# A change to a kernel

A Trainium2 kernel in raw Bass. Each change is traced through the code before it is run; then its result is given, and at the end why.

## The inputs

From the reference program:

~~~python
kernel_name = 'mk_recurrent_d2_jaxref_r8_2af2d1'
~~~

The reference program's inputs, by name, type and shape:

~~~text
L0_attn_x: float32 [8, 512, 128]
L0_attn_Wq: float32 [128, 128]
L0_attn_bq: float32 [128]
L0_attn_Wk: float32 [128, 128]
L0_attn_bk: float32 [128]
L0_attn_Wv: float32 [128, 128]
L0_attn_bv: float32 [128]
L0_attn_Wp: float32 [128, 128]
L0_attn_bp: float32 [128]
L0_ffn_gate_w: float32 [128, 8]
L0_ffn_w_gate: float32 [8, 128, 256]
L0_ffn_w_up: float32 [8, 128, 256]
L0_ffn_w_down: float32 [8, 256, 128]
L0_ffn_ws_gate: float32 [128, 256]
L0_ffn_ws_up: float32 [128, 256]
L0_ffn_ws_down: float32 [256, 128]
L1_attn_Wq: float32 [256, 128]
L1_attn_Wk: float32 [256, 128]
L1_attn_Wv: float32 [128, 128]
L1_attn_Wo: float32 [128, 128]
L1_ffn_cn_w1: float32 [128, 128]
L1_ffn_cn_b1: float32 [128]
L1_ffn_cn_w2: float32 [128, 64]
L1_ffn_cn_b2: float32 [64]
L1_ffn_cn_w3: float32 [64, 32]
L1_ffn_cn_b3: float32 [32]
L1_ffn_cn_w4: float32 [32, 1]
L1_ffn_cn_b4: float32 [1]
L1_ffn_gc_w1: float32 [128, 64]
L1_ffn_gc_b1: float32 [64]
L1_ffn_gc_w2: float32 [64, 32]
L1_ffn_gc_b2: float32 [32]
L1_ffn_gc_w3: float32 [32, 1]
L1_ffn_gc_b3: float32 [1]
L1_ffn_adaptive_range: float32 [1]
~~~

## The kernel

This version passes the check below. Parts that the changes do not touch are left out, as marked.

~~~python
from contextlib import ExitStack
import numpy as np
import concourse.bass as bass
from concourse import mybir
F32 = mybir.dt.float32
BF16 = mybir.dt.bfloat16
U32 = mybir.dt.uint32
ALU = mybir.AluOpType
ACT = mybir.ActivationFunctionType
AX_X = mybir.AxisListType.X
P = 128
C = 128
B, T = 8, 512
TT = T // P
NT = B * TT
H, DH = 16, 8
DQ1 = 16
# ... lines 18 to 22 left out
PAIRS = ((0, 0), (0, 1), (1, 0), (1, 1), (0, 2), (2, 0))
# ... lines 24 to 28 left out
def wait(engine, semaphore, count):
    if isinstance(count, int) and count <= 0:
        return
    engine.wait_ge(semaphore, count)
# ... lines 33 to 53 left out
def build_program(nc, io):
    with ExitStack() as whole:
        def keep(name, shape, dt=F32):
            return whole.enter_context(nc.sbuf_tensor(name, shape, dt))
        S = {}
# ... lines 59 to 70 left out
        S["wT"] = keep("wT", [C, 4 * C])
# ... lines 72 to 86 left out
def prepare_weights(nc, io, S):
    names = ("Wq", "Wk", "Wv", "Wp")
    with ExitStack() as ctx:
        def sb(name, shape, dt=F32):
            return ctx.enter_context(nc.sbuf_tensor(name, shape, dt))
# ... lines 92 to 113 left out
        def _(sp):
# ... lines 115 to 129 left out
            for n, name in enumerate(("Wq", "Wk")):
                for k in range(2):
                    src = io["L1_attn_" + name][k * P:(k + 1) * P, :].rearrange("(h d) c -> d h c", d=DQ1)
# ... lines 133 to 137 left out
        def _(act):
# ... lines 139 to 144 left out
            act.activation(S["wT"][:, :], S["misc"][:, :], ACT.Copy).then_inc(copied, 1)
# ... lines 146 to 172 left out
        def sb(name, shape, dt=F32):
            return ctx.enter_context(nc.sbuf_tensor(f"{tag}_{name}", shape, dt))
# ... lines 175 to 250 left out
def attention0(nc, io, S):
    scale = DH ** -0.5
    with ExitStack() as ctx:
        def sb(name, shape, dt=F32):
            return ctx.enter_context(nc.sbuf_tensor("a0_" + name, shape, dt))
# ... lines 256 to 258 left out
        full = [sb(f"full{i}", [P, T]) for i in range(2)]
        rest = [sb(f"rest{i}", [P, T]) for i in range(2)]
        parts = [sb(f"parts{i}", [P, 3, T], BF16) for i in range(2)]
# ... lines 262 to 266 left out
        nmax = [sb(f"nmax{i}", [P, P]) for i in range(2)]
        nrest = sb("nrest", [STRIP, P])
        nparts = sb("nparts", [STRIP, 3, P], BF16)
        rden = sb("rden", [P, 2, H])
        yn = sb("yn", [P, TT, C])
        yT = sb("yT", [C, T])
        so = sb("so", [P, TT, C])
        cleared = sem("cleared")
        onesset = sem("ones_set")
        xs_in = sem("xs_in")
        q_mm, k_mm, v_mm = sem("q_mm"), sem("k_mm"), sem("v_mm")
        qk_read = sem("qk_read")
        rested = sem("rested")
        second = sem("second")
        split = sem("split")
        stack_a, stack_b = sem("stack_a"), sem("stack_b")
        v_read = sem("v_read")
        max_mm, max_red = sem("max_mm"), sem("max_red")
        nm_mm = sem("nm_mm")
        n0, n1, n2 = sem("n0"), sem("n1"), sem("n2")
        ns_done = sem("ns_done")
        mrows = sem("mrows")
        s_mm, exped = sem("s_mm"), sem("exped")
        av_mm, o_read = sem("av_mm"), sem("o_read")
        c_mm, rec, yn_done = sem("c_mm"), sem("rec"), sem("yn_done")
        yt_mm, yt_read = sem("yt_mm"), sem("yt_read")
        pr_mm, so_done, so_out = sem("pr_mm"), sem("so_done"), sem("so_out")
        bank, quad, av, misc = S["bank"], S["quad"], S["av"], S["misc"]
        wT = S["wT"]
        block = ctx.enter_context(nc.Block())
        STACK = 16 * 2 * len(PAIRS)
        @block.sync
        def _(sp):
            def known(value):
                return value if isinstance(value, int) else sp.snap(sp.to_reg(value))
            def load_xs(b, par, col):
                col = known(col)
                mine, used = known(16 * b), known(b - 1)
                wait(sp, xs_in, mine)
                wait(sp, v_mm, used)
                sp.dma_start(xs[par][:, :], S["xnT"][:, bass.ds(col, T)]).then_inc(xs_in, 16)
            def stack(b, par, half):
                done = stack_b if half else stack_a
                split_now, scores_now, before = known(2 * b + 2), known(64 * (b - 2) + 32 * (half + 1)), known(STACK * b)
                wait(sp, done, before)
                wait(sp, split, split_now)
                wait(sp, s_mm, scores_now)
                rows = slice(64 * half, 64 * half + 64)
                heads = slice(8 * half, 8 * half + 8)
                for n, (i, j) in enumerate(PAIRS):
                    for op, (dst, part) in enumerate(((qs, i), (ks, j))):
                        src = parts[op][rows, part, :]
                        sp.dma_start(dst[par][DH * n:DH * (n + 1), heads, :], src).then_inc(done, 16)
            def max_rows(b, par, half):
                split_now, before = known(2 * b + half + 1), known(48 * (2 * b + half))
                wait(sp, mrows, before)
                wait(sp, ns_done, split_now)
                for i in range(3):
                    sp.dma_start(qs[par][KROWS + i:KROWS + i + 1, 8 * half:8 * half + 8, :],
                                 nparts[:, i, :]).then_inc(mrows, 16)
            def store_s(b, tile0):
                tile0, summed, before = known(tile0), known(b + 1), known(16 * b)
                wait(sp, so_out, before)
# ... lines 330 to 338 stand in the diff
                    stack(i + 2, par, 0)
                if n <= 6:
                    max_rows(i + 1, 1 - par, 0)
                if n <= 5:
                    stack(i + 2, par, 1)
            sp.wait_ge(cleared, 3)
            sp.wait_ge(onesset, 1)
            load_xs(0, 0, 0)
            load_xs(1, 1, T)
            for b in range(2):
                stack(b, b, 0)
                stack(b, b, 1)
            max_rows(0, 0, 0)
            main(0, 0, 0)
            main(1, 1, 1)
            with sp.Fori(1, 3) as j:
                main(j * 2, 0, 2)
                main(j * 2 + 1, 1, 3)
            main(6, 0, 6)
            main(7, 1, 7)
            store_s(7, 7 * TT)
            sp.wait_ge(so_out, 16 * B)
        @block.gpsimd
        def _(pool):
            pool.memset(qs[0][:, :, :].bitcast(U32), 0).then_inc(cleared, 1)
            pool.memset(ks[0][:, :, :].bitcast(U32), 0).then_inc(cleared, 1)
            pool.memset(qs[1][:, :, :].bitcast(U32), 0).then_inc(cleared, 1)
            def split_one(b, op):
                f, r, pt = full[op], rest[op], parts[op]
                wait(pool, qk_read, 2 * b + op + 1)
                pool.tensor_tensor(r[:, :], f[:, :], pt[:, 0, :], ALU.subtract).then_inc(rested, 1)
                pool.tensor_tensor(pt[:, 1, :], f[:, :], pt[:, 0, :], ALU.subtract).then_inc(second, 1)
                wait(pool, rested, 2 * b + op + 1)
                wait(pool, second, 2 * b + op + 1)
                pool.tensor_tensor(pt[:, 2, :], r[:, :], pt[:, 1, :], ALU.subtract).then_inc(split, 1)
            for b in range(2):
                for op in range(2):
                    split_one(b, op)
            for i in range(2):
                for op in range(2):
                    split_one(i + 2, op)
            with pool.Fori(1, 3) as j:
                for n in range(2):
                    for op in range(2):
                        split_one(j * 2 + n + 2, op)
        @block.tensor
        def _(pe):
            def q_k(b, par, op):
                if op == 0:
                    wait(pe, xs_in, 16 * (b + 1))
                pe.matmul(misc[:, :], wT[:, op * C:(op + 1) * C], xs[par][:, :], start=True, stop=True)\
                  .then_inc(k_mm if op else q_mm, 1)
            def values(b, par):
                for t in range(TT):
                    last = pe.matmul(misc[:, t * P:(t + 1) * P], xs[par][:, t * P:(t + 1) * P], wT[:, 2 * C:3 * C],
                                     start=True, stop=True)
                last.then_inc(v_mm, 1)
            def max_tile(b, par, u):
                h, qt = u // TT, u % TT
                if u == 0:
                    wait(pe, stack_a, STACK * (b + 1))
                if u == 32:
                    wait(pe, stack_b, STACK * (b + 1))
# ... lines 402 to 407 left out
            def max_turn(b, half):
                wait(pe, max_red, 32 * b + 16 * (half + 1))
                pe.transpose(misc[:, 0:P], nmax[half][:, :], S["ident"]).then_inc(nm_mm, 1)
# ... lines 411 to 440 left out
            def turn_y(b):
                wait(pe, yn_done, 2 * b + 2)
                for t in range(TT):
                    last = pe.transpose(misc[:, t * P:(t + 1) * P], yn[:, t, :], S["ident"])
                last.then_inc(yt_mm, 1)
            def project(b):
                wait(pe, yt_read, b + 1)
                for t in range(TT):
                    last = pe.matmul(misc[:, t * P:(t + 1) * P], yT[:, t * P:(t + 1) * P], wT[:, 3 * C:4 * C],
# ... lines 450 to 461 left out
            def main(i, par, n):
                for t in range(STEPS):
                    for j in range(GH):
                        score(i, par, t, j)
                        if n <= 6:
                            max_tile(i + 1, 1 - par, 4 * t + j)
                    if t >= 1:
                        weigh(i, par, t - 1)
                    elif n >= 1:
                        weigh(i - 1, 1 - par, STEPS - 1)
                    if t == 1:
                        wait(pe, so_done, i - 1)
                        wait(pe, ns_done, 2 * i + 1)
                        max_turn(i, 1)
                    if t == 2 and n <= 5:
                        wait(pe, ns_done, 2 * i + 2)
                        q_k(i + 2, par, 0)
                    if t == 3 and n <= 5:
                        wait(pe, qk_read, 2 * i + 5)
                        q_k(i + 2, par, 1)
                    if t == 4 and n <= 6:
                        wait(pe, qk_read, 2 * i + 6) if n <= 5 else wait(pe, ns_done, 2 * i + 2)
                        values(i + 1, 1 - par)
                    if 5 <= t <= 8 and n >= 1:
                        if t == 5:
                            wait(pe, v_read, i + 2) if n <= 6 else wait(pe, ns_done, 2 * i + 2)
                        finish_step(i - 1, 1 - par, t - 5, n)
                    if t == 9 and n <= 6:
                        wait(pe, so_done, i) if n >= 1 else wait(pe, v_read, i + 2)
                        max_turn(i + 1, 0)
# ... lines 492 to 499 left out
            values(0, 0)
# ... lines 501 to 506 left out
            with pe.Fori(1, 3) as j:
# ... lines 508 to 512 left out
            pe.wait_ge(so_done, 7)
# ... lines 514 to 516 left out
        def _(act):
            def read_qk(b, op):
                wait(act, k_mm if op else q_mm, b + 1)
                wait(act, stack_b, STACK * b)
                wait(act, split, 2 * b - 1 + op)
                act.activation(full[op][:, :], misc[:, :], ACT.Identity, bias=S["bqk"][:, op:op + 1])
                act.activation(parts[op][:, 0, :], misc[:, :], ACT.Identity, bias=S["bqk"][:, op:op + 1])\
# ... lines 524 to 535 left out
            def read_yT(b):
                wait(act, yt_mm, b + 1)
                wait(act, pr_mm, b)
                act.activation(yT[:, :], misc[:, :], ACT.Copy).then_inc(yt_read, 1)
            def main(i, par, n):
                for t in range(STEPS):
                    exps(i, t)
                    if t == 0 and n >= 1:
                        read_o(i - 1, 1 - par, NG - 1)
                    if t > 0 and t % TT == 0:
                        read_o(i, par, t // TT - 1)
                    if t == 2 and n <= 5:
                        read_qk(i + 2, 0)
                    if t == 3 and n <= 5:
                        read_qk(i + 2, 1)
                    if t == 7 and n >= 1:
                        read_yT(i - 1)
# ... lines 553 to 557 left out
            with act.Fori(1, 3) as j:
# ... lines 559 to 565 left out
        def _(dve):
# ... lines 567 to 582 left out
            def maxima(b, w):
                half = w // 16
                if w % 16 == 0:
                    wait(dve, nm_mm, 2 * b - 1 + half)
                wait(dve, max_mm, 32 * b + w + 1)
                dve.tensor_reduce(nmax[half][:, 2 * (w % 16):2 * (w % 16) + 2], quad[:, 2 * (w % 2):2 * (w % 2) + 2, :],
                                  AX_X, ALU.max, negate=True).then_inc(max_red, 1)
            def split_max(b, half):
                c = 2 * b + half + 1
# ... lines 592 to 600 left out
            def divide(b, pair):
# ... lines 602 to 606 left out
                if pair == 0:
                    wait(dve, yt_mm, b)
                dve.tensor_tensor(yn[:, 2 * pair:2 * pair + 2, :].rearrange("p k (h d) -> p k h d", d=DH),
                                  m[:, :, 0:C].rearrange("p k (h d) -> p k h d", d=DH),
                                  rden[:, :, :, None].broadcast_to([P, 2, H, DH]), ALU.mult).then_inc(yn_done, 1)
            def read_s(b):
                wait(dve, pr_mm, b + 1)
                wait(dve, so_out, 16 * b)
                dve.tensor_tensor(so[:, :, :], misc[:, :].rearrange("p (t c) -> p t c", t=TT),
                                  S["bp"][:, None, :].broadcast_to([P, TT, C]), ALU.add).then_inc(so_done, 1)
            def main(i, par, n):
                for t in range(STEPS):
                    if n <= 6:
                        maxima(i + 1, 2 * t)
                        maxima(i + 1, 2 * t + 1)
                    if t == 1:
                        split_max(i, 1)
                    if t == 4 and n <= 6:
                        read_v(i + 1, 1 - par)
                    if t in (5, 6) and n >= 1:
                        divide(i - 1, t - 5)
                    if t == 8 and n >= 1:
                        read_s(i - 1)
                    if t == 9 and n <= 6:
                        split_max(i + 1, 0)
# ... lines 632 to 637 left out
            with dve.Fori(1, 3) as j:
# ... lines 639 to 648 left out
        def sb(name, shape, dt=F32):
            return ctx.enter_context(nc.sbuf_tensor("r_" + name, shape, dt))
# ... lines 651 to 653 left out
        top = sb("top", [P, NT])
# ... lines 655 to 721 left out
def moe(nc, io, S):
    E = EXPERTS
    UNITS = CHUNKS * (E + 1)
    with ExitStack() as ctx:
        def sb(name, shape, dt=F32):
            return ctx.enter_context(nc.sbuf_tensor("m_" + name, shape, dt))
# ... lines 728 to 740 left out
        prod = sb("prod", [P, TT, C])
# ... lines 742 to 755 left out
        def _(sp):
# ... lines 757 to 772 left out
            def store(b, par):
                tile0, before, done = known(b * TT), known(16 * b), known(b + 1)
                wait(sp, x_out, before)
                wait(sp, x_done, done)
# ... lines 777 to 784 left out
            with sp.Fori(0, B // 2 - 1) as j:
# ... lines 786 to 792 left out
        def _(pe):
# ... lines 794 to 832 left out
            with pe.Fori(1, B // 2) as j:
# ... lines 834 to 836 left out
        def _(act):
# ... lines 838 to 847 left out
            with act.Fori(1, B // 2) as j:
# ... lines 849 to 851 left out
        def _(dve):
# ... lines 853 to 856 left out
            def finish(b, par):
                wait(dve, out_silu, b + 1)
                dve.tensor_tensor(prod[:, :, :], gated[:, :, :], st[par][:, :, :], ALU.mult).then_inc(prod_done, 1)
                wait(dve, prod_done, b + 1)
                wait(dve, x_out, 16 * (b - 1))
                dve.tensor_tensor(xo[par][:, :, :], prod[:, :, :], xt[par][:, :, :], ALU.add).then_inc(x_done, 1)
# ... lines 863 to 874 left out
            with dve.Fori(1, B // 2) as j:
                for par in range(2):
                    sequence(j * 2 + par, par)
def coupling(nc, io, S):
    CYCLES = 3
    D2, D3 = C // 2, C // 4
    with ExitStack() as ctx:
        def sb(name, shape, dt=F32):
            return ctx.enter_context(nc.sbuf_tensor("c_" + name, shape, dt))
# ... lines 884 to 889 left out
        half = sb("half", [P, 4])
# ... lines 891 to 897 left out
        g1, g2, gt, base = sb("g1", [P, B]), sb("g2", [P, B]), sb("gt", [P, B]), sb("base", [P, B])
# ... lines 899 to 913 left out
        def _(sp):
            n = 0
            for dst, name, rows in ((w1, "cn_w1", C), (w2, "cn_w2", C), (w3, "cn_w3", D2), (w4, "cn_w4", D3),
# ... lines 917 to 919 left out
                sp.dma_start(dst[0:rows, :], io["L1_ffn_" + name]).then_inc(loaded, 16)
# ... lines 921 to 938 left out
        def _(pe):
# ... lines 940 to 974 left out
            with pe.Fori(1, CYCLES) as c:
# ... lines 976 to 986 left out
        def _(act):
# ... lines 988 to 993 left out
            act.activation(gt[:, :], misc[:, 32:32 + B], ACT.Tanh, bias=half[:, 1:2], scale=0.5).then_inc(g_act, 1)
            act.wait_ge(prepared, 1)
            def layer(s, n, t):
# ... lines 997 to 1000 left out
                elif s == 1:
                    wait(act, mm[2], n)
                    act.activation(h2[0:D2, :], quad[0:D2, 0, :], ACT.Gelu, bias=bias[0:D2, B2:B2 + 1]).then_inc(lay[1], 1)
                elif s == 2:
                    wait(act, mm[3], n)
                    act.activation(h3[0:D3, :], quad[0:D3, 1, :], ACT.Gelu, bias=bias[0:D3, B3:B3 + 1]).then_inc(lay[2], 1)
                else:
                    wait(act, coupled, n)
                    act.activation(tf[:, :], quad[:, 2, :], ACT.Tanh, bias=half[:, 0:1], scale=0.5).then_inc(lay[3], 1)
            def cycle(c, first):
                for k in range(B):
                    for s in range(4):
                        if not (first and k < s):
                            layer(s, c * B + k - s, item(k - s))
            cycle(0, True)
            with act.Fori(1, CYCLES) as c:
                cycle(c, False)
            for k in range(3):
                for s in range(k + 1, 4):
                    layer(s, CYCLES * B + k - s, item(k - s))
            for t in range(B):
                act.wait_ge(updated, (CYCLES - 1) * B + t + 1)
                wait(act, turned, t - 1)
                act.activation(gate[t % 2][:, :], out[:, cols(t)], ACT.Silu).then_inc(gated, 1)
        @block.vector
        def _(dve):
            for t in range(B):
                last = dve.tensor_reduce(means[:, t:t + 1], S["xnT"][:, cols(t)], AX_X, ALU.add)
            last.then_inc(g_vec, 1)
            dve.wait_ge(g_vec, 1)
            dve.tensor_scalar(context[:, :], means[:, :], 1.0 / T, None, ALU.mult).then_inc(g_vec, 1)
            dve.wait_ge(loaded, LOADED)
            dve.tensor_scalar(half[:, 0:1], bias[:, B4:B4 + 1], 0.5, None, ALU.mult)
            dve.tensor_scalar(half[:, 1:2], bias[:, G3:G3 + 1], 0.5, None, ALU.mult)
            dve.tensor_scalar(half[:, 2:3], bias[:, AR:AR + 1], 0.3, None, ALU.mult)
            dve.tensor_scalar(half[:, 3:4], bias[:, AR:AR + 1], 0.7, None, ALU.mult).then_inc(g_vec, 1)
            dve.wait_ge(g_vec, 3)
            dve.wait_ge(g_act, 3)
            dve.tensor_scalar(base[:, :], gt[:, :], half[:, 3:4], 0.1, ALU.mult, ALU.add).then_inc(g_vec, 1)
            dve.wait_ge(g_vec, 4)
            def update(n, t):
                wait(dve, lay[3], n + 1)
                wait(dve, delta_done, n)
                dve.tensor_scalar(coup[:, :], tf[:, :], half[:, 2:3], base[:, t:t + 1], ALU.mult, ALU.add).then_inc(coupled, 1)
                wait(dve, coupled, n + 1)
                wait(dve, twisted, n + 1)
                wait(dve, updated, n)
                dve.tensor_tensor(delta[:, :], coup[:, :], quad[:, 3, :], ALU.mult).then_inc(delta_done, 1)
                wait(dve, delta_done, n + 1)
                dve.tensor_tensor(out[:, cols(t)], out[:, cols(t)], delta[:, :], ALU.add).then_inc(updated, 1)
            for t in range(B):
                update(t, t)
            with dve.Fori(1, CYCLES) as c:
                for t in range(B):
                    update(c * B + t, t)
            for t in range(B):
                dve.wait_ge(turned, t + 1)
                dve.tensor_copy(S["s"][:, TT * t:TT * (t + 1), :], bank[t % 2][:, :].rearrange("p (m c) -> p m c", m=TT))\
                   .then_inc(stored, 1)
def attention1(nc, io, S):
    with ExitStack() as ctx:
        def sb(name, shape, dt=F32):
            return ctx.enter_context(nc.sbuf_tensor("a1_" + name, shape, dt))
        def sem(name):
            return ctx.enter_context(nc.semaphore("a1_" + name))
# ... lines 1066 to 1072 stand in the diff
        vext = [sb(f"vext{i}", [P, TT, NCOMP]) for i in range(2)]
        probs = sb("probs", [P, 8, T])
        osb = [sb(f"osb{i}", [P, NG, T]) for i in range(2)]
        den = sb("den", [P, 2, H])
        rden = sb("rden", [P, 2, H])
        yn = sb("yn", [P, TT, C])
        yT = sb("yT", [C, T])
        xg = sb("xg", [P, 2, TT, C])
        prod = sb("prod", [P, TT, C])
        so = sb("so", [P, TT, C])
        zeroed, filled = sem("zeroed"), sem("filled")
        xs_in, xg_in = sem("xs_in"), sem("xg_in")
        qk_mm, qk_read, qk_cast = sem("qk_mm"), sem("qk_read"), sem("qk_cast")
        rested, second, split = sem("rested"), sem("second"), sem("split")
        stack_a, stack_b = sem("stack_a"), sem("stack_b")
        v_mm, v_read = sem("v_mm"), sem("v_read")
        s_mm, squared, masked = sem("s_mm"), sem("squared"), sem("masked")
        av_mm, o_read = sem("av_mm"), sem("o_read")
        c_mm, floored, rec, yn_done = sem("c_mm"), sem("floored"), sem("rec"), sem("yn_done")
        yt_mm, yt_read = sem("yt_mm"), sem("yt_read")
        pr_mm, prod_done, so_done, so_out = sem("pr_mm"), sem("prod_done"), sem("so_done"), sem("so_out")
        quad, av, misc = S["quad"], S["av"], S["bank"][0]
        misc2 = S["bank"][1]
        block = ctx.enter_context(nc.Block())
        STACK = 16 * 2 * len(PAIRS)
        @block.sync
        def _(sp):
            def known(value):
                return value if isinstance(value, int) else sp.snap(sp.to_reg(value))
            def load_xs(b, par):
                col, mine, used, projected = known(b * T), known(16 * b), known(b - 1), known(4 * (b - 1))
                wait(sp, xs_in, mine)
                wait(sp, qk_mm, projected)
                wait(sp, v_mm, used)
                sp.dma_start(xs[par][:, :], S["xnT"][:, bass.ds(col, T)]).then_inc(xs_in, 16)
            def load_xg(b):
                tile0, mine, used = known(b * TT), known(32 * b), known(b)
                wait(sp, xg_in, mine)
                wait(sp, so_done, used)
                sp.dma_start(xg[:, 0], S["x"][:, bass.ds(tile0, TT), :]).then_inc(xg_in, 16)
                sp.dma_start(xg[:, 1], S["s"][:, bass.ds(tile0, TT), :]).then_inc(xg_in, 16)
            def stack(b, par, half):
                done = stack_b if half else stack_a
                split_now, scores_now, before = known(4 * b + 2 + 2 * half), known(64 * (b - 2) + 32 * (half + 1)), known(STACK * b)
                wait(sp, done, before)
                wait(sp, split, split_now)
                wait(sp, s_mm, scores_now)
# ... lines 1120 to 1126 stand in the diff
                wait(sp, so_done, summed)
                sp.dma_start(io["out"].rearrange("b (t p) c -> p b t c", p=P)[:, bass.ds(row, 1), :, :],
# ... lines 1129 to 1160 stand in the diff
                wait(pool, rested, c + 1)
                wait(pool, second, c + 1)
# ... lines 1163 to 1173 stand in the diff
                half, op = k // 2, k % 2
                if k == 0:
                    wait(pe, xs_in, 16 * (b + 1))
                w = S["wk1T"] if op else S["wq1T"]
                wait(pe, qk_read, 4 * b + k)
                pe.matmul(misc2[:, :], w[:, half * P:(half + 1) * P], xs[par][:, :], start=True, stop=True).then_inc(qk_mm, 1)
            def values(b, par):
                for t in range(TT):
                    last = pe.matmul(misc[:, t * P:(t + 1) * P], xs[par][:, t * P:(t + 1) * P], S["wv1T"],
                                     start=True, stop=True)
                last.then_inc(v_mm, 1)
            def score(b, par, t, j):
                g, kt = t // TT, t % TT
                h, n = GH * g + j, 4 * t + j
                if t == 0 and j == 0:
                    wait(pe, stack_a, STACK * (b + 1))
                if t == 8 and j == 0:
                    wait(pe, stack_b, STACK * (b + 1))
                wait(pe, squared, 64 * b + n - 3)
                pe.matmul(quad[:, n % 4, kt * P:T], ks[par][:, h, kt * P:(kt + 1) * P], qs[par][:, h, kt * P:T],
                          start=True, stop=True).then_inc(s_mm, 1)
            def weigh(b, par, t):
                g, kt = t // TT, t % TT
                wait(pe, masked, 64 * b + 4 * t + 4)
                if kt == 0:
                    wait(pe, o_read, 4 * b + g)
                if t == 0:
                    wait(pe, v_read, 2 * b + 2)
                for j in range(GH):
                    last = pe.matmul(av[STRIP * j:STRIP * (j + 1), kt * P:T], va[par][:, kt, GH * g + j, :],
                                     probs[:, (4 * t + j) % 8, kt * P:T], start=(kt == 0), stop=(kt == TT - 1))
                last.then_inc(av_mm, 1)
            def gather(b, par, pair):
                if pair == 0:
                    wait(pe, o_read, 4 * b + 4)
                for k in range(2):
                    t = 2 * pair + k
                    for kt in range(t + 1):
                        pe.matmul(misc[:, k * NCOMP:(k + 1) * NCOMP], S["tri"] if kt == t else S["ones"], vext[par][:, kt, :],
                                  start=(kt == 0), stop=False)
                    for g in range(NG):
                        last = pe.matmul(misc[:, k * NCOMP:(k + 1) * NCOMP], osb[par][:, g, t * P:(t + 1) * P],
                                         S["sel"][:, g * NCOMP:(g + 1) * NCOMP], start=False, stop=(g == NG - 1))
                last.then_inc(c_mm, 1)
            def finish_step(i, par, k):
                if k == 0:
                    gather(i, par, 0)
                elif k == 1:
                    wait(pe, yn_done, 2 * i + 1)
                    gather(i, par, 1)
                elif k == 2:
                    wait(pe, yn_done, 2 * i + 2)
                    for t in range(TT):
                        last = pe.transpose(misc[:, t * P:(t + 1) * P], yn[:, t, :], S["ident"])
                    last.then_inc(yt_mm, 1)
                else:
                    wait(pe, yt_read, i + 1)
                    for t in range(TT):
                        last = pe.matmul(misc[:, t * P:(t + 1) * P], yT[:, t * P:(t + 1) * P], S["wo1T"],
                                         start=True, stop=True)
                    last.then_inc(pr_mm, 1)
            def main(i, par, n):
                for t in range(STEPS):
                    for j in range(GH):
                        score(i, par, t, j)
                    if t >= 1:
                        weigh(i, par, t - 1)
                    elif n >= 1:
                        weigh(i - 1, 1 - par, STEPS - 1)
                    if n <= 5 and t in (1, 2, 11, 12):
                        q_k(i + 2, par, t - 1 if t < 8 else t - 9)
                    if 3 <= t <= 6 and n >= 1:
                        if t == 3:
                            wait(pe, v_read, 2 * i + 2)
                        finish_step(i - 1, 1 - par, t - 3)
                    if t == 7 and n <= 6:
                        wait(pe, prod_done, i) if n >= 1 else wait(pe, v_read, 2 * i + 2)
                        values(i + 1, 1 - par)
# ... lines 1252 to 1258 stand in the diff
                main(j * 2, 0, 2)
                main(j * 2 + 1, 1, 3)
            main(B - 2, 0, 6)
            main(B - 1, 1, 7)
            weigh(B - 1, 1, STEPS - 1)
            for k in range(4):
                if k == 0:
                    pe.wait_ge(prod_done, B - 1)
                finish_step(B - 1, 1, k)
        @block.scalar
        def _(act):
            def read_qk(b, k):
                half, op = k // 2, k % 2
                wait(act, qk_mm, 4 * b + k + 1)
                wait(act, split, 4 * b + k - 1)
                act.activation(full[op][:, :], misc2[:, :], ACT.Copy).then_inc(qk_read, 1)
            def squares(b, t):
                kt = t % TT
                for j in range(GH):
                    n = 4 * t + j
                    if j == 0:
                        wait(act, av_mm, 16 * b + t - 1)
                    wait(act, s_mm, 64 * b + n + 1)
                    act.activation(probs[:, n % 8, kt * P:T], quad[:, n % 4, kt * P:T], ACT.Square, bias=1.0, scale=0.25)\
                       .then_inc(squared, 1)
            def read_o(b, par, g):
                wait(act, av_mm, 16 * b + 4 * g + 4)
                wait(act, c_mm, 2 * (b - 1))
                act.activation(osb[par][:, g, :], av[:, :], ACT.Copy).then_inc(o_read, 1)
            def read_yT(b):
                wait(act, yt_mm, b + 1)
                wait(act, pr_mm, b)
                act.activation(yT[:, :], misc[:, :], ACT.Copy).then_inc(yt_read, 1)
            def main(i, par, n):
                for t in range(STEPS):
                    squares(i, t)
                    if t == 0 and n >= 1:
                        read_o(i - 1, 1 - par, NG - 1)
                    if t > 0 and t % TT == 0:
                        read_o(i, par, t // TT - 1)
                    if n <= 5 and t in (1, 2, 11, 12):
                        read_qk(i + 2, t - 1 if t < 8 else t - 9)
                    if t == 5 and n >= 1:
                        read_yT(i - 1)
            for b in range(2):
                for k in range(4):
                    read_qk(b, k)
            main(0, 0, 0)
            main(1, 1, 1)
            with act.Fori(1, B // 2 - 1) as j:
                main(j * 2, 0, 2)
                main(j * 2 + 1, 1, 3)
            main(B - 2, 0, 6)
            main(B - 1, 1, 7)
            read_o(B - 1, 1, NG - 1)
            read_yT(B - 1)
        @block.vector
        def _(dve):
            for i in range(2):
                dve.memset(va[i][:, :, :, :].bitcast(U32), 0).then_inc(zeroed, 1)
            for i in range(2):
                dve.memset(vext[i][:, :, C:NCOMP], 1.0)
            dve.wait_ge(zeroed, 2)
            for i in range(2):
                dve.memset(va[i][:, :, :, DH:DH + 1], 1.0).then_inc(filled, 1)
            dve.wait_ge(filled, 2)
# ... lines 1325 to 1335 stand in the diff
                    n = 4 * t + j
                    block_ = probs[:, n % 8, kt * P:(kt + 1) * P]
                    wait(dve, squared, 64 * b + n + 1)
                    dve.tensor_tensor(block_, block_, S["tri"], ALU.mult).then_inc(masked, 1)
            def read_v(b, par):
                wait(dve, v_mm, b + 1)
                wait(dve, av_mm, 16 * (b - 1))
                wait(dve, c_mm, 2 * (b - 1))
                dve.tensor_copy(va[par][:, :, :, 0:DH], misc[:, :].rearrange("p (t h d) -> p t h d", t=TT, d=DH)).then_inc(v_read, 1)
                dve.tensor_copy(vext[par][:, :, 0:C], misc[:, :].rearrange("p (t c) -> p t c", t=TT)).then_inc(v_read, 1)
            def divide(b, pair):
                c = 2 * b + pair + 1
                wait(dve, c_mm, c)
                m = misc[:, 0:2 * NCOMP].rearrange("p (k n) -> p k n", k=2)
                dve.tensor_scalar(den[:, :, :], m[:, :, C:NCOMP], 2 * EPS_L1, None, ALU.add).then_inc(floored, 1)
                wait(dve, floored, c)
                dve.reciprocal(rden[:, :, :], den[:, :, :]).then_inc(rec, 1)
                wait(dve, rec, c)
                if pair == 0:
                    wait(dve, yt_mm, b)
                dve.tensor_tensor(yn[:, 2 * pair:2 * pair + 2, :].rearrange("p k (h d) -> p k h d", d=DH),
                                  m[:, :, 0:C].rearrange("p k (h d) -> p k h d", d=DH),
                                  rden[:, :, :, None].broadcast_to([P, 2, H, DH]), ALU.mult).then_inc(yn_done, 1)
            def result(b):
                wait(dve, pr_mm, b + 1)
                wait(dve, xg_in, 32 * (b + 1))
                dve.tensor_tensor(prod[:, :, :], misc[:, :].rearrange("p (t c) -> p t c", t=TT), xg[:, 1], ALU.mult).then_inc(prod_done, 1)
                wait(dve, prod_done, b + 1)
                wait(dve, so_out, 16 * b)
                dve.tensor_tensor(so[:, :, :], prod[:, :, :], xg[:, 0], ALU.add).then_inc(so_done, 1)
            def main(i, par, n):
                for t in range(STEPS):
                    mask(i, t)
                    if n <= 5 and t in (1, 2, 11, 12):
                        cast(i + 2, t - 1 if t < 8 else t - 9)
                    if t in (3, 4) and n >= 1:
                        divide(i - 1, t - 3)
                    if t == 6 and n >= 1:
                        result(i - 1)
                    if t == 7 and n <= 6:
                        read_v(i + 1, 1 - par)
            for b in range(2):
                for k in range(4):
                    cast(b, k)
            read_v(0, 0)
            main(0, 0, 0)
            main(1, 1, 1)
            with dve.Fori(1, B // 2 - 1) as j:
                main(j * 2, 0, 2)
                main(j * 2 + 1, 1, 3)
            main(B - 2, 0, 6)
            main(B - 1, 1, 7)
            divide(B - 1, 0)
            divide(B - 1, 1)
            result(B - 1)
_INS = ["L0_attn_x", "L0_attn_Wq", "L0_attn_bq", "L0_attn_Wk", "L0_attn_bk", "L0_attn_Wv", "L0_attn_bv", "L0_attn_Wp",
        "L0_attn_bp", "L0_ffn_gate_w", "L0_ffn_w_gate", "L0_ffn_w_up", "L0_ffn_w_down", "L0_ffn_ws_gate",
        "L0_ffn_ws_up", "L0_ffn_ws_down", "L1_attn_Wq", "L1_attn_Wk", "L1_attn_Wv", "L1_attn_Wo", "L1_ffn_cn_w1",
        "L1_ffn_cn_b1", "L1_ffn_cn_w2", "L1_ffn_cn_b2", "L1_ffn_cn_w3", "L1_ffn_cn_b3", "L1_ffn_cn_w4",
        "L1_ffn_cn_b4", "L1_ffn_gc_w1", "L1_ffn_gc_b1", "L1_ffn_gc_w2", "L1_ffn_gc_b2", "L1_ffn_gc_w3",
        "L1_ffn_gc_b3", "L1_ffn_adaptive_range"]
def kernel(**inputs):
    import concourse.bacc as bacc
    from concourse.bass_utils import run_bass_kernel_spmd
    nc = bacc.Bacc("TRN2", target_bir_lowering=False, num_devices=1)
    arrays = {f"in_{name}": np.ascontiguousarray(inputs[name]) for name in _INS}
    arrays["in_shape_constants"] = shape_constants()
    io = {}
    for name, a in arrays.items():
        io[name[3:]] = nc.dram_tensor(name, a.shape, mybir.dt.from_np(a.dtype), kind="ExternalInput").ap()
    io["out"] = nc.dram_tensor("out_0", (B, T, C), F32, kind="ExternalOutput").ap()
    build_program(nc, io)
    r = run_bass_kernel_spmd(nc, [arrays], core_ids=[0])
    return r.results[0]["out_0"]
~~~

## The check

Each version is built for the chip and then run in the instruction-level simulator with its race detector on. The run must end, and the outputs must be finite and agree with the reference within bounds. A version can fail by a data race, a semaphore race, a deadlock, NaN or inf, wrong values, a read of memory that it has not written, or a refusal by the build. The simulator fills memory that was never written with NaN and refuses most reads of bytes that still belong to an earlier tile.

## Change 1, to the kernel above

~~~diff
--- before.py
+++ after.py
@@ -330,9 +330,9 @@
                 wait(sp, so_done, summed)
                 sp.dma_start(S["s"][:, bass.ds(tile0, TT), :], so[:, :, :]).then_inc(so_out, 16)
             def main(i, par, n):
-                max_rows(i, par, 1)
                 if n <= 5:
                     load_xs(i + 2, par, (i + 2) * T)
+                max_rows(i, par, 1)
                 if n >= 1:
                     store_s(i - 1, (i - 1) * TT)
                 if n <= 5:
@@ -1066,7 +1066,7 @@
         xs = [sb(f"xs{i}", [C, T]) for i in range(2)]
         full = [sb(f"full{i}", [P, T]) for i in range(2)]
         rest = [sb(f"rest{i}", [P, T]) for i in range(2)]
-        parts = [sb(f"parts{i}", [P, 3, T], BF16) for i in range(2)]
+        parts = [sb(f"parts{i}", [P, 3, T], BF16) for i in range(4)]
         qs = [sb(f"qs{i}", [KROWS, H, T], BF16) for i in range(2)]
         ks = [sb(f"ks{i}", [KROWS, H, T], BF16) for i in range(2)]
         va = [sb(f"va{i}", [P, TT, H, STRIP]) for i in range(2)]
@@ -1120,7 +1120,7 @@
                 heads = slice(8 * half, 8 * half + 8)
                 for n, (i, j) in enumerate(PAIRS):
                     for op, (dst, part) in enumerate(((qs, i), (ks, j))):
-                        sp.dma_start(dst[par][DQ1 * n:DQ1 * (n + 1), heads, :], parts[op][:, part, :]).then_inc(done, 16)
+                        sp.dma_start(dst[par][DQ1 * n:DQ1 * (n + 1), heads, :], parts[2 * half + op][:, part, :]).then_inc(done, 16)
             def store(b):
                 row, summed, before = known(b), known(b + 1), known(16 * b)
                 wait(sp, so_out, before)
@@ -1129,32 +1129,37 @@
                              so[:, :, :]).then_inc(so_out, 16)
             def main(i, par, n):
                 if n <= 5:
-                    load_xs(i + 2, par)
+                    stack(i + 2, par, 0)
                 if n >= 1:
                     store(i - 1)
                     load_xg(i)
+                if n <= 4:
+                    load_xs(i + 3, 1 - par)
                 if n <= 5:
-                    stack(i + 2, par, 0)
                     stack(i + 2, par, 1)
             load_xs(0, 0)
             load_xs(1, 1)
             load_xg(0)
-            for b in range(2):
-                stack(b, b, 0)
-                stack(b, b, 1)
+            stack(0, 0, 0)
+            stack(0, 0, 1)
+            load_xs(2, 0)
+            stack(1, 1, 0)
+            stack(1, 1, 1)
             main(0, 0, 0)
             main(1, 1, 1)
-            with sp.Fori(1, B // 2 - 1) as j:
+            with sp.Fori(1, B // 2 - 2) as j:
                 main(j * 2, 0, 2)
                 main(j * 2 + 1, 1, 3)
+            main(B - 4, 0, 4)
+            main(B - 3, 1, 5)
             main(B - 2, 0, 6)
             main(B - 1, 1, 7)
             store(B - 1)
             sp.wait_ge(so_out, 16 * B)
         @block.gpsimd
         def _(pool):
-            def split_one(c, op):
-                f, r, pt = full[op], rest[op], parts[op]
+            def split_one(c, k):
+                f, r, pt = full[k % 2], rest[k % 2], parts[k]
                 wait(pool, qk_cast, c + 1)
                 pool.tensor_tensor(r[:, :], f[:, :], pt[:, 0, :], ALU.subtract).then_inc(rested, 1)
                 pool.tensor_tensor(pt[:, 1, :], f[:, :], pt[:, 0, :], ALU.subtract).then_inc(second, 1)
@@ -1163,11 +1168,11 @@
                 pool.tensor_tensor(pt[:, 2, :], r[:, :], pt[:, 1, :], ALU.subtract).then_inc(split, 1)
             for b in range(4):
                 for k in range(4):
-                    split_one(4 * b + k, k % 2)
+                    split_one(4 * b + k, k)
             with pool.Fori(1, B // 2 - 1) as j:
                 for n in range(2):
                     for k in range(4):
-                        split_one(8 * j + (4 * (n + 2) + k), k % 2)
+                        split_one(8 * j + (4 * (n + 2) + k), k)
         @block.tensor
         def _(pe):
             def q_k(b, par, k):
@@ -1252,7 +1257,8 @@
             for b in range(2):
                 for k in range(4):
                     q_k(b, b, k)
-            values(0, 0)
+                if b == 0:
+                    values(0, 0)
             main(0, 0, 0)
             main(1, 1, 1)
             with pe.Fori(1, B // 2 - 1) as j:
@@ -1325,11 +1331,8 @@
             def cast(b, k):
                 half, op = k // 2, k % 2
                 wait(dve, qk_read, 4 * b + k + 1)
-                if half == 0:
-                    wait(dve, stack_b, STACK * b)
-                else:
-                    wait(dve, stack_a, STACK * (b + 1))
-                dve.tensor_copy(parts[op][:, 0, :], full[op][:, :]).then_inc(qk_cast, 1)
+                wait(dve, stack_b if half else stack_a, STACK * b)
+                dve.tensor_copy(parts[k][:, 0, :], full[op][:, :]).then_inc(qk_cast, 1)
             def mask(b, t):
                 kt = t % TT
                 for j in range(GH):
~~~

### Trace

1. Hunks in order.
   - a0 sync `main`: `load_xs(i + 2, …)` moves ahead of `max_rows(i, par, 1)`. It touches `xs`, `xs_in`, `v_mm`, `mrows`, `ns_done`.
   - a1 `parts`: two buffers become four.
   - a1 `stack`: the source becomes `parts[2 * half + op]`.
   - a1 sync `main`: the order becomes `stack(i+2,0)`, `store`, `load_xg`, `load_xs(i+3)`, `stack(i+2,1)`. The prologue adds `load_xs(2, 0)`, and the `Fori` shrinks to one trip.
   - a1 gpsimd: `split_one(c, k)` uses `parts[k]`.
   - a1 PE: `values(0, 0)` runs after q_k of batch 0.
   - a1 `cast`: one wait of `STACK * b` on the half's own semaphore, and it writes `parts[k]`.

2. a0 move: can the earlier load overwrite live `xs`? `load_xs(b)` waits `xs_in >= 16*b` and `v_mm >= b - 1`. For b=2 that is `v_mm >= 1`, meaning values(0) is complete. For b=5 it is 4, meaning values(3), issued in PE main(2) at t=4. `values(i+1, …)` in main(i) gives `v_mm` = i+2, so the wait for i+1 was already satisfied in main(i-1). The q_k reads of batch i in the steady state are issued earlier on PE. The skill's TensorE page says MATMULs start and complete in program order, so `v_mm` covers them. The order of the a0 prologue around `values(0, 0)` is partly left out.

3. Can `max_rows` now come too late? It waits `ns_done >= 2*i + 2`, produced at DVE t=1 of main(i), and the load in front needs only main(i-1) work. PE at t=2 waits on this load for q_k(i+2), and the load no longer stands behind `ns_done`. No cycle appears.

4. a1 `parts` ownership: k=0,1 belong to half 0 and k=2,3 to half 1. `stack` reads `2*half + op`, the same index as k. `split_one(4*b + k, k)` and `split_one(8*j + (4*(n+2)+k), k)` keep k. For j=1, n=0, k=3 the count is c=19, which is batch 4, k=3. Plane 0 is written by `cast`, and planes 1 and 2 by gpsimd, all before `wait(sp, split, split_now)`. For b=0, half 0 waits split 2 and half 1 waits split 4.

5. Does the weaker `cast` wait leave a WAR? Batch 1, k=2 waits `stack_b >= 192`, so all twelve DMAs of stack(0,1) have landed. Batch 1, k=0 waits `stack_a >= 192`. Batch 7, k=3 waits `stack_b >= 1344`, which is stack(6,1). Gpsimd's rewrite of planes 1 and 2 follows `qk_cast`, which follows that wait. Gpsimd's earlier reads of `parts[k]` precede `split`, which `stack` waited on. The removed `stack_a >= STACK*(b+1)` protected only the buffer once shared by both halves, and that sharing is gone.

6. `full` and `rest` are still two each. `wait(act, split, 4 * b + k - 1)` equals c-1, so splits through c-2 are complete, c-2 being the last user of `full[op]`. `rest` stays on gpsimd with the same indices and waits.

7. `load_xs(i+3, 1-par)`: batch i+3 has parity 1-par. It waits `qk_mm >= 4*(i+2)` and `v_mm >= i+2`, covering both readers of batch i+1 in that buffer. For i=0, b=3: `qk_mm` 8 and `v_mm` 2, the latter from `values(1)` at t=7 of main(0). The prologue `load_xs(2,0)` needs `qk_mm` 4 and `v_mm` 1, and `values(0,0)` now follows q_k(0). It writes `misc` = bank 0, while q_k writes `misc2` = bank 1, and `misc` has no earlier a1 user.

8. Is there a cycle on the sync queue? main(i) first waits split `4*(i+2)+2` and s_mm `64*i+32`. q_k(i+2, 0) at t=1 needs `xs_in >= 16*(i+3)`, loaded in sync main(i-1) or, for i=0, in the prologue. `store(i-1)` needs t=6 of DVE. `load_xs(i+3)` needs t=7 of PE. `stack(i+2,1)` needs t=11 and t=12 and all 64 scores of main(i). `cast(i+2, 2)` needs stack(i+1,1), queued at the end of sync main(i-1). PE, DVE and scalar reach these points without anything later on sync.

9. Trips: prologue loads 0,1,2. main(0), main(1), j=1 (i=2,3) and main(4) load 3 to 7. n=5 skips, and stacks run through batch 7. `xs_in` is gated at `16*b` before each load, so no two loads share the count in flight. The `stack_*` counts are gated in the same way.

10. Space. Growth is 2 × 3 × 512 × 2 = 6144 bytes per partition. The a1 list is fully printed:
    - `xs`, `full`, `rest`: 12288
    - `parts`: 12288
    - `qs` and `ks`: 4 × 16384 = 65536
    - `va` (STRIP 32, since four strips fill `av`): 16384
    - `vext` (NCOMP = 144 from `m[:, :, C:NCOMP]` into H=16): 4608
    - `probs`: 16384
    - `osb` (NG 4): 16384
    - `den`, `rden`: 256
    - `yn`, `yT`: 4096
    - `xg`: 4096
    - `prod`, `so`: 4096

    Sum: 156416.

11. Kept tensors read here: `xnT`, `x` and `s` at fp32, 4096 values per partition, are 49152. The sync-queue copies cannot cast, so fp32 `xs` and `xg` fix that dtype. `wT` is 2048, `wq1T` and `wk1T` 2048, `wv1T` and `wo1T` 1024, `sel` 4 × 144 × 4 = 2304, and `tri`, `ones`, `ident` 1536. Sum: 58112. `S["bp"]` and `bqk` add roughly 520 more.

12. Total: 156416 + 58112 = 214528, about 215048 with the biases. The skill's SBUF page gives 224 KiB minus a 16 KiB descriptor scratch, about 208 KiB = 212992 usable. The excess is at least 1536 bytes. Before the change the sum was 208384 to 208904, which fits and agrees with the passing version. The kept declarations are mostly left out. `xnT` is read by DVE and `s` written by DVE, so both are SBUF. `x` is only seen under a DMA, so its placement in SBUF is inferred. If it were in DRAM the total would be about 198 KB and would fit.

13. Weighing: the waits close in every traced place. The riskiest reuse, `cast` into `parts[k]`, is closed by `wait(dve, stack_b if half else stack_a, STACK * b)`. The remaining fault is the per-partition total, which is met at build time before anything runs. The forecast is that allocation in `attention1` runs out of SBUF, with the placement of `x` and the exact reserve as the uncertainty.

Verdict before the run: the build refuses it (chance of passing: 42 in 100).

### Result

The version was refused by the build.

~~~text
AssertionError: ran out of SBUF while allocating tensor a1_xg (dt.float32[128, 2, 4, 128]); need 4096B, have 3648B (base=225696, top=229344)
  line 1410, in kernel: build_program(nc, io)
  line 86, in build_program: attention1(nc, io, S)
  line 1080, in attention1: xg = sb("xg", [P, 2, TT, C])
  line 1063, in sb: return ctx.enter_context(nc.sbuf_tensor("a1_" + name, shape, dt))
~~~

## Trying a fix

Steps 10 to 13 found it. From `a1_xg` on, `xg`, `prod` and `so` need 8192 bytes and 3648 remain: 4544 short, caused by the 6144 of `parts` in `range(4)`. Storing `r` in `full` frees 4096, and `prod` in `xg[:, 1]` frees 2048, keeping four `parts`.

~~~diff
--- before.py
+++ after.py
@@ -1066,5 +1066,4 @@
         xs = [sb(f"xs{i}", [C, T]) for i in range(2)]
         full = [sb(f"full{i}", [P, T]) for i in range(2)]
-        rest = [sb(f"rest{i}", [P, T]) for i in range(2)]
         parts = [sb(f"parts{i}", [P, 3, T], BF16) for i in range(4)]
         qs = [sb(f"qs{i}", [KROWS, H, T], BF16) for i in range(2)]
@@ -1079,5 +1078,5 @@
         yT = sb("yT", [C, T])
         xg = sb("xg", [P, 2, TT, C])
-        prod = sb("prod", [P, TT, C])
+        prod = xg[:, 1]
         so = sb("so", [P, TT, C])
         zeroed, filled = sem("zeroed"), sem("filled")
@@ -1160,11 +1159,11 @@
         def _(pool):
             def split_one(c, k):
-                f, r, pt = full[k % 2], rest[k % 2], parts[k]
+                f, pt = full[k % 2], parts[k]
                 wait(pool, qk_cast, c + 1)
-                pool.tensor_tensor(r[:, :], f[:, :], pt[:, 0, :], ALU.subtract).then_inc(rested, 1)
                 pool.tensor_tensor(pt[:, 1, :], f[:, :], pt[:, 0, :], ALU.subtract).then_inc(second, 1)
+                wait(pool, second, c + 1)
+                pool.tensor_tensor(f[:, :], f[:, :], pt[:, 0, :], ALU.subtract).then_inc(rested, 1)
                 wait(pool, rested, c + 1)
-                wait(pool, second, c + 1)
-                pool.tensor_tensor(pt[:, 2, :], r[:, :], pt[:, 1, :], ALU.subtract).then_inc(split, 1)
+                pool.tensor_tensor(pt[:, 2, :], f[:, :], pt[:, 1, :], ALU.subtract).then_inc(split, 1)
             for b in range(4):
                 for k in range(4):
~~~

At `xg` 7744 bytes should be free against 6144 for `xg` and `so`, leaving 1600. Pool rewrites `full` only after `qk_cast` and `second`, and scalar refills it after `split`. The in-place product is consumed before `so_done`, which `load_xg` awaits. The values stay the same. The risk is that the build error hid a fault in the reordered sync queue; the traced waits close, so passing is likely. Chance of passing: 86 in 100.

The patched version passed the check.

The run confirms that the patched version fits and passes the race detector and the value check; it was not run on a chip. The patch cures the fault for the check and keeps all of the change. No wait stood between the two first subtractions before; the wait on `second` now stands between them. Holding `prod` in `xg[:, 1]` adds no wait, since `load_xg` already waited on `so_done`. No run tested either saving alone.

## Why change 1 failed

The rule that decides the case comes from the message: an allocation must fit between base and top. In the kernel before the change, two `parts` buffers left 6144 − 4544 = 1600 bytes spare after `so`, which is what protected the same `xg` line.

Both savings rest on order. `wait(pool, second, c + 1)` ends the last other read of the old `full` before it is overwritten in place. `wait(act, split, 4 * b + k - 1)` ends the last read of the remainder before scalar refills it. `wait(sp, so_done, used)` in `load_xg` ends the last read of the product before `xg[:, 1]` is loaded again.

On a chip. The build refuses this version, so no program exists and nothing reaches a chip.

The trace in hindsight. Steps 10 to 12 decided it. Recounted, the sums 156416, 58112 and 214528 and the growth of 6144 hold. "The excess is at least 1536 bytes" stands as a lower bound: the message implies 4544. Kept tensors declared in left-out lines may account for part of the difference. Step 12 inferred that `x` lies in SBUF and took the 208 KiB limit from the skill's SBUF page. The message shows a top of 229344, which is 224 KiB less 32 bytes, and does not say whether the 16 KiB scratch is inside base, so it settles the overflow but not that accounting. The order arguments of steps 2 to 9 were not run in the failing version. The patched version passed with the four `parts` and the moved loads kept, which supports them, except that it has no separate `rest` as step 6 describes.

To carry over. When a change multiplies a buffer in a nearly full kernel, add up every live per-partition byte, kept tensors included, before tracing waits. If space is recovered by sharing a buffer, check that a wait, or a chain of waits, orders each old reader before the new writer, or that some other guaranteed order does.
